# Filler matmuls that keep TensorE clocked up in the stalls of attention and at the start of the mixture

A Trainium2 kernel in raw Bass, reviewed for correctness before it was run.

## The reference

~~~python
import numpy as np
import jax
import jax.numpy as jnp
def _softmax(x, axis=-1):
    return jax.nn.softmax(x, axis=axis)
def _gelu(x):
    return jax.nn.gelu(x, approximate=True)
def _silu(x):
    return jax.nn.silu(x)
def _sigmoid(x):
    return jax.nn.sigmoid(x)
def _layernorm(x, axis=-1, eps=1e-05):
    m = jnp.mean(x, axis=axis, keepdims=True)
    v = jnp.var(x, axis=axis, keepdims=True)
    return (x - m) / jnp.sqrt(v + eps)
def _scatter_add(tgt, idx, src, axis=0):
    return tgt.at[idx].add(src)
def _segment_sum(src, seg, n):
    return jax.ops.segment_sum(src, seg, n)
kernel_name = 'mk_decoder_preln_d1_seqx_r8_d22f24'
def setup_inputs(seed: int=0):
    np.random.seed(seed)
    _w = jnp.asarray
    def _rec_inputs():
        import jax
        import jax.numpy as jnp
        _rk = jax.random.key(seed)
        x = 7.22e-05 + 1 * jax.random.normal(jax.random.fold_in(_rk, 1), (16, 128, 256), jnp.float32)
        _lenS = 128 - jax.random.randint(jax.random.fold_in(_rk, 7), (16,), 0, max(1, 128 // 4) + 1, jnp.int32)
        _lenS2 = 128 - jax.random.randint(jax.random.fold_in(_rk, 8), (16,), 0, max(1, 128 // 4) + 1, jnp.int32)
        _ctx_1024P = jax.random.normal(jax.random.fold_in(_rk, 11), (16, 16, 128), jnp.float32)
        _ctx_1024c = jax.random.dirichlet(jax.random.fold_in(_rk, 511), 0.3 * jnp.ones((16,), jnp.float32), (16, 128))
        _ctx_1024t = jnp.einsum('bsk,bkd->bsd', _ctx_1024c, _ctx_1024P)
        _ctx_1024t = _ctx_1024t * jax.lax.rsqrt(jnp.mean(jnp.square(_ctx_1024t)) + 1e-12) * 0.953939
        ctx_1024 = -1.39393e-06 + 0.999914 * (_ctx_1024t + 0.3 * jax.random.normal(jax.random.fold_in(_rk, 611), (16, 128, 128), jnp.float32))
        fside_BxSx2_0 = jax.random.uniform(jax.random.fold_in(_rk, 12), (16, 128, 2), jnp.float32, 0.0, 0.999707)
        return (x, ctx_1024, fside_BxSx2_0)
    x, ctx_1024, fside_BxSx2_0 = _rec_inputs()
    def _L0_attn_setup():
        import jax, jax.numpy as jnp
        import numpy as np
        H = 16
        D_MODEL = 256
        HEAD_DIM = D_MODEL // H
        B, S = (4, 256)
        key = jax.random.key(seed)
        ks = jax.random.split(key, 9)
        std = D_MODEL ** (-0.5)
        hidden_states = jax.random.normal(ks[0], (B, S, D_MODEL), dtype=jnp.float32)
        q_w = jax.random.normal(ks[1], (H * HEAD_DIM, D_MODEL), dtype=jnp.float32) * std
        k_w = jax.random.normal(ks[2], (HEAD_DIM, D_MODEL), dtype=jnp.float32) * std
        v_w = jax.random.normal(ks[3], (HEAD_DIM, D_MODEL), dtype=jnp.float32) * std
        o_w = jax.random.normal(ks[4], (D_MODEL, H * HEAD_DIM), dtype=jnp.float32) * std
        q_b = jnp.zeros((H * HEAD_DIM,), dtype=jnp.float32)
        k_b = jnp.zeros((HEAD_DIM,), dtype=jnp.float32)
        v_b = jnp.zeros((HEAD_DIM,), dtype=jnp.float32)
        o_b = jnp.zeros((D_MODEL,), dtype=jnp.float32)
        return {'hidden_states': hidden_states, 'q_w': q_w, 'q_b': q_b, 'k_w': k_w, 'k_b': k_b, 'v_w': v_w, 'v_b': v_b, 'o_w': o_w, 'o_b': o_b}
    _L0_attn_all = _L0_attn_setup()
    _L0_attn_in = {k: v for k, v in _L0_attn_all.items() if k in ('q_w', 'q_b', 'k_w', 'k_b', 'v_w', 'v_b', 'o_w', 'o_b')}
    del _L0_attn_all
    def _L0_xattn_setup():
        import jax, jax.numpy as jnp
        import numpy as np
        DIM = 256
        CTX_DIM = 128
        N_HEADS = 32
        HEAD_DIM = DIM // N_HEADS
        POS_DIM = 2
        B, N, CTXN = (2, 256, 256)
        ROPE_BASE = 10000.0
        def apply_axial_rope(x, pos):
            b, n, h, d = x.shape
            p = pos.shape[-1]
            dpa = d // p
            half = dpa // 2
            freqs = ROPE_BASE ** (-jnp.arange(half, dtype=x.dtype) / half)
            ang = pos[..., :, None] * freqs
            cos = jnp.cos(ang)[:, :, None, :, :]
            sin = jnp.sin(ang)[:, :, None, :, :]
            xr = x.reshape(b, n, h, p, half, 2)
            x1, x2 = (xr[..., 0], xr[..., 1])
            out = jnp.stack([x1 * cos - x2 * sin, x1 * sin + x2 * cos], axis=-1)
            return out.reshape(b, n, h, d)
        key = jax.random.key(seed)
        ks = jax.random.split(key, 8)
        x = jax.random.normal(ks[0], (B, N, DIM), jnp.float32)
        ctx = jax.random.normal(ks[1], (B, CTXN, CTX_DIM), jnp.float32)
        pos_map = jax.random.uniform(ks[2], (B, N, POS_DIM), jnp.float32)
        ctx_pos_map = jax.random.uniform(ks[3], (B, CTXN, POS_DIM), jnp.float32)
        Wq = jax.random.normal(ks[4], (DIM, DIM), jnp.float32) / np.sqrt(DIM)
        Wkv = jax.random.normal(ks[5], (CTX_DIM, 2 * DIM), jnp.float32) / np.sqrt(CTX_DIM)
        Wout = jax.random.normal(ks[6], (DIM, DIM), jnp.float32) / np.sqrt(DIM)
        bout = jnp.zeros((DIM,), jnp.float32)
        return {'x': x, 'ctx': ctx, 'pos_map': pos_map, 'ctx_pos_map': ctx_pos_map, 'Wq': Wq, 'Wkv': Wkv, 'Wout': Wout, 'bout': bout}
    _L0_xattn_all = _L0_xattn_setup()
    _L0_xattn_in = {k: v for k, v in _L0_xattn_all.items() if k in ('Wq', 'Wkv', 'Wout', 'bout')}
    del _L0_xattn_all
    def _L0_ffn_setup():
        import jax, jax.numpy as jnp
        import numpy as np
        B, S, H = (2, 256, 256)
        E, K = (16, 4)
        I_MOE, I_SH = (176, 704)
        key = jax.random.key(seed)
        ks = jax.random.split(key, 9)
        def w(k, shape, fan_in):
            return jax.random.normal(k, shape, jnp.float32) * fan_in ** (-0.5)
        return {'hidden_states': jax.random.normal(ks[0], (B, S, H), jnp.float32), 'router_w': w(ks[1], (E, H), H), 'w_gate': w(ks[2], (E, H, I_MOE), H), 'w_up': w(ks[3], (E, H, I_MOE), H), 'w_down': w(ks[4], (E, I_MOE, H), I_MOE), 'sh_gate': w(ks[5], (H, I_SH), H), 'sh_up': w(ks[6], (H, I_SH), H), 'sh_down': w(ks[7], (I_SH, H), I_SH), 'sh_gate_w': w(ks[8], (H, 1), H)}
    _L0_ffn_all = _L0_ffn_setup()
    _L0_ffn_in = {k: v for k, v in _L0_ffn_all.items() if k in ('router_w', 'w_gate', 'w_up', 'w_down', 'sh_gate', 'sh_up', 'sh_down', 'sh_gate_w')}
    del _L0_ffn_all
    return {'x': x, 'ctx_1024': ctx_1024, 'fside_BxSx2_0': fside_BxSx2_0, 'L0_attn_q_w': _L0_attn_in['q_w'], 'L0_attn_q_b': _L0_attn_in['q_b'], 'L0_attn_k_w': _L0_attn_in['k_w'], 'L0_attn_k_b': _L0_attn_in['k_b'], 'L0_attn_v_w': _L0_attn_in['v_w'], 'L0_attn_v_b': _L0_attn_in['v_b'], 'L0_attn_o_w': _L0_attn_in['o_w'], 'L0_attn_o_b': _L0_attn_in['o_b'], 'L0_xattn_Wq': _L0_xattn_in['Wq'], 'L0_xattn_Wkv': _L0_xattn_in['Wkv'], 'L0_xattn_Wout': _L0_xattn_in['Wout'], 'L0_xattn_bout': _L0_xattn_in['bout'], 'L0_ffn_router_w': _L0_ffn_in['router_w'], 'L0_ffn_w_gate': _L0_ffn_in['w_gate'], 'L0_ffn_w_up': _L0_ffn_in['w_up'], 'L0_ffn_w_down': _L0_ffn_in['w_down'], 'L0_ffn_sh_gate': _L0_ffn_in['sh_gate'], 'L0_ffn_sh_up': _L0_ffn_in['sh_up'], 'L0_ffn_sh_down': _L0_ffn_in['sh_down'], 'L0_ffn_sh_gate_w': _L0_ffn_in['sh_gate_w']}
def reference(x, ctx_1024, fside_BxSx2_0, L0_attn_q_w, L0_attn_q_b, L0_attn_k_w, L0_attn_k_b, L0_attn_v_w, L0_attn_v_b, L0_attn_o_w, L0_attn_o_b, L0_xattn_Wq, L0_xattn_Wkv, L0_xattn_Wout, L0_xattn_bout, L0_ffn_router_w, L0_ffn_w_gate, L0_ffn_w_up, L0_ffn_w_down, L0_ffn_sh_gate, L0_ffn_sh_up, L0_ffn_sh_down, L0_ffn_sh_gate_w):
    import jax
    import jax.numpy as jnp
    def _L0_attn_ref(hidden_states, q_w, q_b, k_w, k_b, v_w, v_b, o_w, o_b):
        import jax, jax.numpy as jnp
        import numpy as np
        H = 16
        D_MODEL = 256
        HEAD_DIM = D_MODEL // H
        B, S = (4, 256)
        b, s, _ = hidden_states.shape
        q = (hidden_states @ q_w.T + q_b).reshape(b, s, H, HEAD_DIM)
        k = hidden_states @ k_w.T + k_b
        v = hidden_states @ v_w.T + v_b
        scores = jnp.einsum('bqhd,bkd->bhqk', q, k) / HEAD_DIM ** 0.5
        causal = jnp.triu(jnp.ones((s, s), dtype=bool), k=1)
        scores = jnp.where(causal[None, None], -jnp.inf, scores)
        attn = jax.nn.softmax(scores.astype(jnp.float32), axis=-1).astype(q.dtype)
        out = jnp.einsum('bhqk,bkd->bqhd', attn, v).reshape(b, s, H * HEAD_DIM)
        return out @ o_w.T + o_b
    def _L0_xattn_ref(x, ctx, pos_map, ctx_pos_map, Wq, Wkv, Wout, bout):
        import jax, jax.numpy as jnp
        import numpy as np
        DIM = 256
        CTX_DIM = 128
        N_HEADS = 32
        HEAD_DIM = DIM // N_HEADS
        POS_DIM = 2
        B, N, CTXN = (2, 256, 256)
        ROPE_BASE = 10000.0
        def apply_axial_rope(x, pos):
            b, n, h, d = x.shape
            p = pos.shape[-1]
            dpa = d // p
            half = dpa // 2
            freqs = ROPE_BASE ** (-jnp.arange(half, dtype=x.dtype) / half)
            ang = pos[..., :, None] * freqs
            cos = jnp.cos(ang)[:, :, None, :, :]
            sin = jnp.sin(ang)[:, :, None, :, :]
            xr = x.reshape(b, n, h, p, half, 2)
            x1, x2 = (xr[..., 0], xr[..., 1])
            out = jnp.stack([x1 * cos - x2 * sin, x1 * sin + x2 * cos], axis=-1)
            return out.reshape(b, n, h, d)
        b, n, _ = x.shape
        ctx_n = ctx.shape[1]
        q = (x @ Wq).reshape(b, n, N_HEADS, HEAD_DIM)
        k, v = jnp.split(ctx @ Wkv, 2, axis=-1)
        k = k.reshape(b, ctx_n, N_HEADS, HEAD_DIM)
        v = v.reshape(b, ctx_n, N_HEADS, HEAD_DIM)
        q = apply_axial_rope(q, pos_map)
        k = apply_axial_rope(k, ctx_pos_map)
        scale = 1.0 / np.sqrt(HEAD_DIM).astype(np.float32)
        logits = jnp.einsum('bqhd,bkhd->bhqk', q, k) * scale
        w = jax.nn.softmax(logits, axis=-1)
        attn = jnp.einsum('bhqk,bkhd->bqhd', w, v)
        attn = attn.reshape(b, n, N_HEADS * HEAD_DIM)
        return attn @ Wout + bout
    def _L0_ffn_ref(hidden_states, router_w, w_gate, w_up, w_down, sh_gate, sh_up, sh_down, sh_gate_w):
        import jax, jax.numpy as jnp
        import numpy as np
        B, S, H = (2, 256, 256)
        E, K = (16, 4)
        I_MOE, I_SH = (176, 704)
        orig = hidden_states.shape
        h = hidden_states.reshape(-1, orig[-1])
        N = h.shape[0]
        logits = h @ router_w.T
        probs = jax.nn.softmax(logits.astype(jnp.float32), axis=-1)
        top_vals, top_idx = jax.lax.top_k(probs, K)
        top_vals = top_vals / jnp.maximum(top_vals.sum(-1, keepdims=True), 1e-09)
        top_vals = top_vals.astype(h.dtype)
        comb = jnp.zeros((N, E), h.dtype).at[jnp.arange(N)[:, None], top_idx].add(top_vals)
        g = jnp.einsum('nh,ehi->eni', h, w_gate)
        u = jnp.einsum('nh,ehi->eni', h, w_up)
        y = jnp.einsum('eni,eih->enh', jax.nn.silu(g) * u, w_down)
        routed = jnp.einsum('enh,ne->nh', y, comb)
        shared = jax.nn.silu(h @ sh_gate) * (h @ sh_up) @ sh_down
        sg = jax.nn.sigmoid(h @ sh_gate_w)
        return (routed + sg * shared).reshape(orig)
    x = x + _L0_attn_ref(_layernorm(x, axis=-1), L0_attn_q_w, L0_attn_q_b, L0_attn_k_w, L0_attn_k_b, L0_attn_v_w, L0_attn_v_b, L0_attn_o_w, L0_attn_o_b)
    x = x + _L0_xattn_ref(_layernorm(x, axis=-1), ctx_1024, fside_BxSx2_0, fside_BxSx2_0, L0_xattn_Wq, L0_xattn_Wkv, L0_xattn_Wout, L0_xattn_bout)
    x = x + _L0_ffn_ref(_layernorm(x, axis=-1), L0_ffn_router_w, L0_ffn_w_gate, L0_ffn_w_up, L0_ffn_w_down, L0_ffn_sh_gate, L0_ffn_sh_up, L0_ffn_sh_down, L0_ffn_sh_gate_w)
    return x
_drawn_inputs = setup_inputs
def setup_inputs(seed=0):
    import zlib
    import numpy as np
    out = dict(_drawn_inputs(seed))
    spreads = {'L0_attn_q_b': (0.0, 0.1),
     'L0_attn_k_b': (0.0, 0.1),
     'L0_attn_v_b': (0.0, 0.1),
     'L0_attn_o_b': (0.0, 0.1),
     'L0_xattn_bout': (0.0, 0.1)}
    factors = {}
    for name, (base, spread) in spreads.items():
        noise = np.random.default_rng([zlib.crc32(name.encode()), seed]).standard_normal(out[name].shape)
        drawn = base * np.exp(spread * noise) if base else spread * noise
        out[name] = jnp.asarray(drawn.astype(out[name].dtype))
    for name, factor in factors.items():
        out[name] = (out[name] * factor).astype(out[name].dtype)
    return out
~~~

## The kernel before

This version passed the check below.

Parts that the change does not touch are left out, as marked.

~~~python
from contextlib import ExitStack
import concourse.bass as bass
from concourse import mybir
F32 = mybir.dt.float32
F32R = mybir.dt.float32r
BF16 = mybir.dt.bfloat16
I32 = mybir.dt.int32
U32 = mybir.dt.uint32
ALU = mybir.AluOpType
ACT = mybir.ActivationFunctionType
AX = mybir.AxisListType
P = 128
NB = 16
D = 256
KC = D // P
UH = 16
HD_A = 16
HD_B = 8
NH_B = 32
CTX = 128
EPS = 1e-5
MASKED = -1e30
VW = 32
BEHIND = 19
NE, TOPK, FE = 16, 4, 176
NSH = 4
TOK = NB * P
TT = 512
NT = TOK // TT
FS = NSH * FE
NCH = -(-FS // P)
UNITS = NCH * NT
ET = 3
EARLY = ET * NCH
FD = FE // 2
NBLK = TOPK * TOK // P + NE - 1
WXW = 4 * FE + 2 * D
DX = D + NE
HC = 8
RING = 8
AHEAD_G = 6
RANK_AT, TABLE_AT, OUT_AT = 0, 3, 5
FREQ1 = 10000.0 ** -0.5
TWO_PI_HI = 6.28125
TWO_PI_LO = 2 * 3.141592653589793 - 6.28125
ROUND = 1.5 * 2 ** 23
PI_IN = 3.1415925
def need(eng, sem, value):
    if isinstance(value, int) and value <= 0:
        return
    eng.wait_ge(sem, value)
def by_strip(row):
    return row.rearrange("p (k i y d) -> p y k i d", k=2, i=4, y=2)
def prepare(nc, io, g, tmp):
    early = ExitStack()
    def sb(name, shape, dt=F32):
        return tmp.enter_context(nc.sbuf_tensor(name, shape, dt))
    def sem(name):
        g["spent"].append(early.enter_context(nc.semaphore(name)))
        return g["spent"][-1]
    qo_nat = sb("qo_nat", [P, 2, KC, D])
    kvr_nat = sb("kvr_nat", [NE + 1, 3, D])
    bias_row = sb("bias_row", [1, D + P])
    qb_dh = sb("qb_dh", [1, D])
    vb_row = sb("vb_row", [1, HD_A])
    vb_heads = sb("vb_heads", [1, P])
    vb_wide = sb("vb_wide", [P, P])
    one = sb("one", [1, 1])
    wq_nat = sb("wq_nat", [P, KC, D])
    pos = sb("pos", [P, NB, 2])
    ang = sb("ang", [P, 2, NB, 4])
    turns = sb("turns", [P, 2, NB * 4])
    trig = g["trig"]
    x, s1, mid, acc = g["x"], g["s1"], g["mid"], g["acc"]
    ident, nident, identb = g["ident"], g["nident"], g["identb"]
    q_in, o_in, kv_in, row_in, pos_in, ob_in, wb_in = (sem(n) for n in ("q_in", "o_in", "kv_in", "row_in", "pos_in", "ob_in", "wb_in"))
    cleared, built, consts = sem("cleared"), sem("built"), sem("consts")
    wT_done, wT_out, turned, trig_done = (sem(n) for n in ("wT_done", "wT_out", "turned", "trig_done"))
    permuted = sem("permuted")
    turned_row = sem("turned_row")
    g["ready"] = {"built": built, "consts": consts, "wT_out": wT_out, "permuted": permuted,
                  "wb_in": wb_in, "trig_done": trig_done}
    early.close()
    def sync(sp):
        for k in range(KC):
            sp.dma_start(qo_nat[:, 0, k], io["q_w"][P * k:P * k + P, :]).then_inc(q_in, 16)
        sp.dma_start(x[:, 0:4, :], io["x"][0:4].rearrange("b p d -> p b d")).then_inc(g["x_in"][0], 16)
        for i, name in enumerate(("k_w", "v_w", "router_w")):
            sp.dma_start(kvr_nat[0:UH, i], io[name]).then_inc(kv_in, 16)
        sp.dma_start(kvr_nat[NE:NE + 1, 2], io["sh_gate_w"].rearrange("k n -> n k")).then_inc(kv_in, 16)
        sp.dma_start(qo_nat[:, 1], io["o_w"].rearrange("(r p) n -> p r n", p=P)).then_inc(o_in, 16)
# ... lines 92 to 109 left out
    def gpsimd(pool):
# ... lines 111 to 114 left out
        nc.gpsimd.memset(nident[:], 0.0).then_inc(cleared, 1)
        nc.gpsimd.memset(g["mask_q"][:], 0.0).then_inc(cleared, 1)
        pool.wait_ge(cleared, 5)
        for t, v in ((ident, 1.0), (nident, -1.0)):
            nc.gpsimd.affine_select(out=t[:], in_=t[:], compare_op=ALU.not_equal, fill=v, base=0,
                                    pattern=[[-1, P]], channel_multiplier=1).then_inc(built, 1)
        nc.gpsimd.affine_select(out=g["mask_q"][:], in_=g["mask_q"][:], compare_op=ALU.is_ge, fill=MASKED, base=0,
                                pattern=[[0, 4], [-1, P]], channel_multiplier=1).then_inc(built, 1)
        pool.wait_ge(built, 1)
        nc.gpsimd.tensor_copy(identb[:], ident[:]).then_inc(built, 1)
        nc.gpsimd.memset(g["ln_eps"][:], EPS).then_inc(built, 1)
        nc.gpsimd.memset(g["zero"][:], 0.0).then_inc(built, 1)
        nc.gpsimd.memset(g["ln_pow"][:], -0.5).then_inc(built, 1)
        pool.wait_ge(built, 7)
    def vector(dve):
# ... lines 130 to 138 left out
        for k in range(KC):
            for r in range(2):
                nc.vector.tensor_copy(by_strip(g["wqT"][:, k, :])[:, r],
                                      s1[:, 0, P * (2 * k + r):P * (2 * k + r) + P].rearrange("p (k i d) -> p k i d", k=2, i=4)).then_inc(wT_out, 1)
        dve.wait_ge(wT_done, 2)
        dve.wait_ge(consts, 2)
# ... lines 145 to 153 left out
    def vector_out(dve):
        dve.wait_ge(wT_done, 4)
        nc.vector.tensor_copy(g["woT"][:].rearrange("p k n -> p (k n)"), s1[:, 1, :]).then_inc(wT_out, 1)
        dve.wait_ge(wT_done, 5)
        dve.wait_ge(ob_in, 32)
        nc.vector.tensor_tensor(g["ob"][:, 0, :], s1[:, 0, 0:D], g["ob"][:, 0, :], ALU.add).then_inc(wT_out, 1)
    def vector_trig(dve):
        dve.wait_ge(pos_in, 16)
# ... lines 162 to 187 left out
    def tensor(pe):
        pe.wait_ge(built, 2)
        pe.wait_ge(q_in, 32)
        for k in range(KC):
            for r in range(2):
                last = nc.tensor.transpose(s1[:, 0, P * (2 * k + r):P * (2 * k + r) + P], qo_nat[:, 0, r, P * k:P * k + P], ident[:])
        last.then_inc(wT_done, 1)
        pe.wait_ge(kv_in, 64)
# ... lines 196 to 203 left out
        for c in range(2):
            nc.tensor.matmul(acc[:, c:c + 1], qb_dh[:, P * c:P * c + P], one[:], start=True, stop=True)
        nc.tensor.matmul(acc[:, 3:4], vb_heads[:], one[:], start=True, stop=True)
        nc.tensor.matmul(acc[:, 2:3], bias_row[:, D:D + P], one[:], start=True, stop=True).then_inc(wT_done, 1)
    def tensor_out(pe):
        pe.wait_ge(o_in, 16)
        for k in range(KC):
            for r in range(2):
                last = nc.tensor.transpose(s1[:, 1, P * (2 * k + r):P * (2 * k + r) + P], qo_nat[:, 1, r, P * k:P * k + P], ident[:])
        last.then_inc(wT_done, 1)
        pe.wait_ge(turned_row, 3)
        pe.wait_ge(wT_out, 10)
        for k in range(KC):
            last = nc.tensor.matmul(s1[:, 0, 0:D], vb_wide[:], g["woT"][:, k, :], start=(k == 0), stop=(k == KC - 1))
        last.then_inc(wT_done, 1)
    return {"sync": sync, "scalar": scalar, "scalar_trig": scalar_trig, "gpsimd": gpsimd, "vector": vector, "vector_out": vector_out,
            "vector_trig": vector_trig, "vector_later": vector_later, "tensor": tensor, "tensor_out": tensor_out}
def self_attention(nc, g, tmp):
    def sb(name, shape, dt=F32):
        return tmp.enter_context(nc.sbuf_tensor(name, shape, dt))
    def sem(name):
        return tmp.enter_context(nc.semaphore(name))
    x, s1, s2, mid, acc = g["x"], g["s1"], g["s2"], g["mid"], g["acc"]
    SL, VS = 4, 8
    trig, wide, rope = g["trig"], g["wide"], g["rope"]
    qa = sb("a_q", [P, SL, 4, P])
    ka = sb("a_k", [P, SL, P])
    v = sb("a_v", [P, VS, VW])
    stats = sb("a_stats", [P, 2, 6])
# ... lines 233 to 243 left out
    oT = sb("a_oT", [P, 2, KC, P])
    stack_in = [sem(f"stack_in{i}") for i in range(SL)]
    mrow_in = [sem(f"mrow_in{i}") for i in range(2)]
    (init, ln_stats, ln_aggr, eps_done, rstd_done, xn_done, trx_done, xnT_done, proj_done, qkv_out, ob_added, s1_done, max_done,
# ... lines 248 to 252 left out
    FIRST, LAST = -7, NB + 1
# ... lines 254 to 263 left out
    def first_bank(i):
        return s2[:, 0, i, :] if i < 2 else s1[:, i - 2, :]
    def second_bank(i):
        return s2[:, i // 2, i % 2, :]
    def sync(sp, c):
        b = c + 1
        if there(b):
            sp.wait_ge(mT_out, b + 1)
            sp.dma_start(qa[HD_A:P:32, b % SL], mT[:, b % 2, :]).then_inc(mrow_in[b % 2], 16)
        b = c + 4
        if there(b):
            sp.wait_ge(qkv_out, b + 1)
            for i in range(4):
                sp.dma_start(qa[32 * i:32 * i + HD_A, b % SL, 2:4, :], qa[32 * i + HD_A:32 * i + 32, b % SL, 0:2, :]).then_inc(stack_in[b % SL], 16)
    def gpsimd(pool, c):
        for u in range(2):
# ... lines 280 to 296 left out
    def vector(dve, c):
        h = c + 2
        if there(h):
            need(dve, mT_done, h - 1)
            dve.wait_ge(s1_done, h + 1)
            nc.vector.tensor_reduce(mx[:, h % 2, 0:8], s2[:, 0].rearrange("p a (n k) -> p (a n) k", n=4), AX.X, ALU.max).then_inc(max_done, 1)
            nc.vector.tensor_reduce(mx[:, h % 2, 8:16], s1[:].rearrange("p a (n k) -> p (a n) k", n=4), AX.X, ALU.max).then_inc(max_done, 1)
        b = c - 2
        if there(b):
# ... lines 306 to 339 left out
    def scalar(act, c):
# ... lines 341 to 348 left out
        if there(b):
            act.wait_ge(mT_done, b + 1)
            if b >= 2:
                act.wait_ge(mrow_in[b % 2], 16 * (b // 2))
            nc.scalar.copy(mT[:, b % 2, :], s1[0:UH, 0, 0:P]).then_inc(mT_out, 1)
        exps(c, 1)
        b = c - 1
# ... lines 356 to 372 left out
        if there(b):
            act.wait_ge(proj_done, b + 1)
            need(act, s2_done, b - SL + 1)
            need(act, pv_done, b - VS + 1)
            if b == 0:
                act.wait_ge(init, 1)
                act.wait_ge(g["ready"]["wT_out"], 9)
            for k in range(KC):
                nc.scalar.activation(qa[:, b % SL, k, :], mid[:, P * k:P * k + P], ACT.Identity, bias=g["qkb"][:, k:k + 1])
            nc.scalar.activation(ka[:, b % SL, :], mid[:, 2 * P:3 * P], ACT.Identity, bias=g["qkb"][:, 2:3])
            nc.scalar.copy(v[:, b % VS, 0:HD_A], mid[:, 3 * P:3 * P + HD_A]).then_inc(qkv_out, 1)
    def tensor(pe, c):
        def shifted(b):
# ... lines 386 to 394 left out
            for i in range(4):
                rows = slice(32 * i, 32 * i + HD_A + 1)
                last = nc.tensor.matmul(second_bank(i), ka[rows, b % SL, :], qa[rows, b % SL], start=True, stop=True)
            last.then_inc(s2_done, 1)
        def turn_max(b):
            if not there(b):
                return
            pe.wait_ge(max_done, 2 * b + 2)
            nc.tensor.matmul(s1[:, 0, 0:P], mx[:, b % 2, :], g["nident"][:], start=True, stop=True).then_inc(mT_done, 1)
        def values(b):
            if not there(b):
# ... lines 406 to 408 left out
            for half in range(2):
                for n in range(4):
                    last = nc.tensor.matmul(acc[VW * n:VW * n + VW, 2 * P * half:2 * P * half + 2 * P], v[:, b % VS, :],
                                            pt[:, b % 2, n // 2, 4 * (n % 2) + 2 * half:4 * (n % 2) + 2 * half + 2, :], start=True, stop=True)
            last.then_inc(pv_done, 1)
        def scores(b, c):
            if not there(b):
                return
            pe.wait_ge(stack_in[b % SL], 16 * 4 * (b // SL + 1))
            if b == 0:
                pe.wait_ge(g["ready"]["built"], 7)
            if there(c):
                pe.wait_ge(exp_done, 2 * c + 1)
            for i in range(4):
                if i == 2:
                    if b == 0:
                        pe.wait_ge(g["ready"]["wT_out"], 11)
                    need(pe, max_done, 2 * b)
                    need(pe, mT_out, b)
                nc.tensor.matmul(first_bank(i), g["identb"][:], g["mask_q"][:], start=True, stop=False)
            for n in range(4):
                for i in range(4):
                    rows = slice(32 * i, 32 * i + HD_A)
                    last = nc.tensor.matmul(first_bank(i)[:, P * n:P * n + P], qa[rows, b % SL, n, :], ka[rows, b % SL, :], start=False, stop=(n == 3))
            last.then_inc(s1_done, 1)
        shifted(c)
        turn_max(c + 1)
        values(c - 1)
        for n in tables(c):
            pe.wait_ge(widened, 4 * n + 4)
            pe.wait_ge(qkv_out, upto(c + 3))
            for q in range(4):
                last = nc.tensor.transpose(mid[:, P * q:P * q + P], wide[:, n % 2, q, :], g["ident"][:])
            last.then_inc(tab_done, 1)
        scores(c + 2, c)
        b = c - 2
        if there(b):
            pe.wait_ge(o_normed, b + 1)
            if there(c):
                pe.wait_ge(exp_done, 2 * c + 2)
            for k in range(KC):
                last = nc.tensor.transpose(s2[:, 1, 1, P * k:P * k + P], o[:, b % 2, P * k:P * k + P], g["ident"][:])
            last.then_inc(trO_done, 1)
        b = c + 5
        if there(b):
            pe.wait_ge(xn_done, b + 1)
            if there(c):
                pe.wait_ge(exp_done, 2 * c + 2)
            need(pe, xnT_done, b)
            for k in range(KC):
                last = nc.tensor.transpose(s2[:, 1, 0, P * k:P * k + P], xn[:, b % 2, P * k:P * k + P], g["ident"][:])
            last.then_inc(trx_done, 1)
        b = c - 1
        if there(b):
            pe.wait_ge(sums_out, b + 1)
            for i in range(4):
                last = nc.tensor.transpose(acc[:, P * i:P * i + P], sums[:, P * i:P * i + P], g["ident"][:])
            last.then_inc(tb_done, 1)
        b = c - 2
        if there(b):
            pe.wait_ge(oT_done, b + 1)
            for k in range(KC):
                last = nc.tensor.matmul(s2[:, 1, 1, D:2 * D], oT[:, b % 2, k, :], g["woT"][:, k, :], start=(k == 0), stop=(k == KC - 1))
            last.then_inc(out_done, 1)
        b = c + 4
        if there(b):
            pe.wait_ge(xnT_done, b + 1)
            need(pe, qkv_out, b)
            need(pe, tab_out, min(c, 8))
            if b == 0:
                pe.wait_ge(g["ready"]["wT_out"], 9)
            for m in range(2):
                for k in range(KC):
                    nc.tensor.matmul(mid[:, P * m:P * m + P], g["wqT"][:, k, P * m:P * m + P], xnT[:, b % 2, k, :],
                                     start=(k == 0), stop=(k == KC - 1))
            for k in range(KC):
                nc.tensor.matmul(mid[:, 2 * P:3 * P], g["wkT"][:, k, :], xnT[:, b % 2, k, :], start=(k == 0), stop=(k == KC - 1))
            for k in range(KC):
                last = nc.tensor.matmul(mid[:, 3 * P:3 * P + HD_A], xnT[:, b % 2, k, :], g["wvT"][:, k, :], start=(k == 0), stop=(k == KC - 1))
            last.then_inc(proj_done, 1)
    return sync, gpsimd, vector, scalar, tensor
def cross_attention(nc, io, g, before, tmp):
    def sb(name, shape, dt=F32):
        return tmp.enter_context(nc.sbuf_tensor(name, shape, dt))
    def sem(name):
        return tmp.enter_context(nc.semaphore(name))
    x, s1, s2, mid, acc = g["x"], g["s1"], g["s2"], g["mid"], g["acc"]
    NH = 2 * NB
    SL = 4
    qk = sb("b_qk", [P, SL, 8, 2, P])
    rot = sb("b_rot", [P, 2, 2, 2, P])
    by_cos = sb("b_by_cos", [P, 2, 2, P])
    by_sin = sb("b_by_sin", [P, 2, 2, P])
    v = sb("b_v", [P, 2, 4, 2, 4, VW])
    stats = sb("b_stats", [P, 2, 6])
    mv = sb("b_mv", [P, 2, 2])
    rstd = sb("b_rstd", [P, 2, 2])
    xn = sb("b_xn", [P, 2, D])
# ... lines 507 to 520 left out
    oT = sb("b_oT", [P, 2, KC, P])
    qk_in = [sem(f"qk_in{i}") for i in range(SL)]
    mrow_in = [sem(f"b_mrow_in{i}") for i in range(2)]
    ctx_in = [sem(f"ctx_in{i}") for i in range(2)]
# ... lines 525 to 533 left out
    FIRST, LAST = -8, NH + 6
    STACK = 16 * 8
    g["cross"] = {"init": init, "zeroed": zeroed, "mx": mx, "qk": qk, "v": v, "xcT_done": xcT_done, "steps": (FIRST, LAST)}
    def half(h):
        return 0 <= h < NH
    def batch(n):
        return n // 2 if n % 2 == 0 and 0 <= n < NH else None
    def turned(c):
        return (c + 1) // 2 if c % 2 and -1 <= c < NH - 1 else None
    def columns(tile, b):
        return tile[b // 4][:, :, P * (b % 4):P * (b % 4) + P]
    def first_bank(i):
        return s2[:, 0, i, :] if i < 2 else s1[:, i - 2, :]
    def second_bank(i):
        return s2[:, i // 2, i % 2, :]
    def sync(sp, c):
# ... lines 550 to 561 left out
        if b is not None:
            sp.wait_ge(mT_out, b + 1)
            sp.dma_start(qk[HD_B:P:32, b % SL, :, 0, :], mT[:, b % 2, :]).then_inc(mrow_in[b % 2], 16)
        b = batch(c + 5)
        if b is not None:
            need(sp, s2_done, 2 * (b - SL) + 2)
            for part in range(2):
                sp.wait_ge(rot_done, 2 * b + part + 1)
                for i in range(4):
                    sp.dma_start(qk[32 * i + 4 * part:32 * i + 4 * part + 4, b % SL], rot[32 * i:32 * i + 32, b % 2, part]).then_inc(qk_in[b % SL], 16)
    def gpsimd(pool, c):
        b = batch(c + 8)
# ... lines 574 to 579 left out
        if b is not None:
            pool.wait_ge(cos_done, b + 1)
            pool.wait_ge(sin_done, b + 1)
            if b >= 2:
                pool.wait_ge(qk_in[(b - 2) % SL], STACK * ((b - 2) // SL + 1))
            nc.gpsimd.tensor_tensor(rot[:, b % 2, 0], by_cos[:, 0], by_sin[:, 1], ALU.subtract).then_inc(rot_done, 1)
            nc.gpsimd.tensor_tensor(rot[:, b % 2, 1], by_cos[:, 1], by_sin[:, 0], ALU.add).then_inc(rot_done, 1)
# ... lines 587 to 622 left out
    def vector_scores(dve, c):
        h = c + 3
        if half(h):
# ... lines 626 to 628 left out
            nc.vector.tensor_reduce(rows[:, 0:2], s2[:, 0].rearrange("p a (n k) -> p a n k", n=4), AX.X, ALU.max).then_inc(max_done, 1)
            nc.vector.tensor_reduce(rows[:, 2:4], s1[:].rearrange("p a (n k) -> p a n k", n=4), AX.X, ALU.max).then_inc(max_done, 1)
        b = batch(c - 2)
        if b is not None:
# ... lines 633 to 658 left out
    def scalar(act, c):
# ... lines 660 to 669 left out
        if b is not None:
            act.wait_ge(mT_done, b + 1)
            if b >= 2:
                act.wait_ge(mrow_in[b % 2], 16 * (b // 2))
            nc.scalar.copy(mT[:, b % 2, :], s1[0:NH_B, 0, 0:P]).then_inc(mT_out, 1)
        exps(c, 1)
        b = batch(c - 2)
# ... lines 677 to 713 left out
    def tensor(pe, c):
        def shifted(h):
# ... lines 716 to 719 left out
            pe.wait_ge(mrow_in[(h // 2) % 2], 16 * (h // 4 + 1))
            pe.wait_ge(max_done, 2 * min(h + 2, NH - 1) + 1)
            need(pe, exp_done, 2 * h)
            need(pe, v_out, min((h + 1) // 2, NB - 1) + 1)
            need(pe, xcT_done, min((h + 6) // 2, NB - 1) + 1)
            need(pe, oT_done, (h - 4) // 2 + 1)
            need(pe, e_full, 2 * ((h - 8) // 2 + 1))
            need(pe, e_logit_out, (h - 9) // 2 + 1)
            for n in range(4):
                for i in range(4):
                    rows = slice(32 * i, 32 * i + HD_B + 1)
                    pair = qk[rows, (h // 2) % SL, 2 * n + h % 2]
                    last = nc.tensor.matmul(second_bank(i)[:, P * n:P * n + P], pair[:, 1, :], pair[:, 0, :], start=(n == 0), stop=(n == 3))
            last.then_inc(s2_done, 1)
        def turn_max(b):
            if b is None:
                return
            pe.wait_ge(max_done, 4 * b + 4)
            nc.tensor.matmul(s1[:, 0, 0:P], mx[:, b % 2, :], g["nident"][:], start=True, stop=True).then_inc(mT_done, 1)
        def values(h):
            if not half(h):
                return
            b, u = h // 2, h % 2
            if h == 0:
                pe.wait_ge(before["o_normed"], NB)
            pe.wait_ge(exp_done, 2 * h + 2)
            if u == 0:
                need(pe, o_normed, b)
                pe.wait_ge(v_out, b + 1)
            for i in range(4):
                for n in range(4):
                    last = nc.tensor.matmul(acc[VW * n:VW * n + VW, P * i:P * i + P], v[:, b % 2, i, u, n, :], pt[:, u, i // 2, 4 * (i % 2) + n, :],
                                            start=(u == 0 and i == 0), stop=(u == 1 and i == 3))
            last.then_inc(pv_done, 1)
        def scores(h, c):
            if not half(h):
                return
            b, u = h // 2, h % 2
            if u == 0:
                pe.wait_ge(qk_in[b % SL], STACK * (b // SL + 1))
            if h == 0:
                pe.wait_ge(before["exp_done"], 2 * NB)
                pe.wait_ge(before["max_done"], 2 * NB)
                pe.wait_ge(before["mT_out"], NB)
            need(pe, max_done, 2 * h)
            need(pe, mT_out, h // 2)
            if half(c):
                pe.wait_ge(exp_done, 2 * c + 1)
            for n in range(4):
                for i in range(4):
                    pair = qk[32 * i:32 * i + HD_B, b % SL, 2 * n + u]
                    last = nc.tensor.matmul(first_bank(i)[:, P * n:P * n + P], pair[:, 0, :], pair[:, 1, :], start=(n == 0), stop=(n == 3))
            last.then_inc(s1_done, 1)
        shifted(c)
        turn_max(turned(c))
        values(c - 1)
        scores(c + 3, c)
        b = batch(c - 8)
        if b is not None:
            pe.wait_ge(e_full, 2 * b + 2)
            if half(c):
                pe.wait_ge(exp_done, 2 * c + 2)
            for k in range(KC):
                last = nc.tensor.matmul(s2[:, 1, 0, 3 * P:3 * P + NE + 1], xeT[:, b % 2, k, :], g["wr"][:, k, :], start=(k == 0), stop=(k == KC - 1))
            last.then_inc(e_logit_done, 1)
        b = batch(c + 2)
        if b is not None:
            if half(c):
                pe.wait_ge(exp_done, 2 * c + 2)
            pe.wait_ge(xcT_done, min((c + 6) // 2, NB - 1) + 1)
            nc.tensor.matmul(s2[:, 1, 0, 0:D], xcT[:, b % 4, KC, :], g["wkv"][:, D:2 * D], start=True, stop=True).then_inc(vp_done, 1)
        b = batch(c - 2)
        if b is not None:
            pe.wait_ge(sums_out, b + 1)
            for i in range(4):
                last = nc.tensor.transpose(acc[:, P * i:P * i + P], sums[:, P * i:P * i + P], g["ident"][:])
            last.then_inc(tb_done, 1)
        b = batch(c + 6)
        if b is not None:
            pe.wait_ge(xcT_done, b + 1)
            need(pe, x_added, (c - 4) // 2 + 1)
            if b == 0:
                pe.wait_ge(before["qkv_out"], NB)
                pe.wait_ge(g["ready"]["permuted"], 6)
                pe.wait_ge(g["ready"]["wb_in"], 48)
            for part in range(2):
                for k in range(KC):
                    nc.tensor.matmul(mid[:, 2 * P * part:2 * P * part + P], g["wqB"][:, k, part, :], xcT[:, b % 4, k, :], start=(k == 0), stop=(k == KC - 1))
                last = nc.tensor.matmul(mid[:, 2 * P * part + P:2 * P * part + 2 * P], g["wkB"][:, part, :], xcT[:, b % 4, KC, :], start=True, stop=True)
            last.then_inc(proj_done, 1)
        b = batch(c - 3)
        if b is not None:
            pe.wait_ge(o_normed, b + 1)
            if half(c):
                pe.wait_ge(exp_done, 2 * c + 2)
            for k in range(KC):
                last = nc.tensor.transpose(s2[:, 1, 1, P * k:P * k + P], o[:, b % 2, P * k:P * k + P], g["ident"][:])
            last.then_inc(trO_done, 1)
        b = batch(c - 7)
        if b is not None:
            pe.wait_ge(e_xn_done, b + 1)
            if half(c):
                pe.wait_ge(exp_done, 2 * c + 2)
            need(pe, e_full, 2 * b)
            for k in range(KC):
                last = nc.tensor.transpose(s2[:, 1, 1, D + P * k:D + P * k + P], xe[:, b % 2, P * k:P * k + P], g["ident"][:])
            last.then_inc(e_trx_done, 1)
        b = batch(c + 7)
        if b is not None:
            pe.wait_ge(xn_done, b + 1)
            pe.wait_ge(ctx_in[b % 2], 16 * (b // 2 + 1))
            if half(c):
                pe.wait_ge(exp_done, 2 * c + 2)
            if c < 0:
                pe.wait_ge(before["exp_done"], 2 * min(c + BEHIND + 1, NB))
                pe.wait_ge(before["xnT_done"], NB)
            need(pe, v_out, min((c + 1) // 2, NB - 1) + 1)
            for k in range(KC):
                nc.tensor.transpose(s2[:, 1, 0, P * k:P * k + P], xn[:, b % 2, P * k:P * k + P], g["ident"][:])
            nc.tensor.transpose(s2[:, 1, 0, 2 * P:3 * P], ctx[:, b % 2, :], g["ident"][:]).then_inc(trx_done, 1)
        b = batch(c - 3)
        if b is not None:
            pe.wait_ge(oT_done, b + 1)
            pe.wait_ge(sin_done, min((c + 5) // 2, NB - 1) + 1)
            for k in range(KC):
                last = nc.tensor.matmul(mid[:, 0:D], oT[:, b % 2, k, :], g["wout"][:, k, :], start=(k == 0), stop=(k == KC - 1))
            last.then_inc(out_done, 1)
    return sync, gpsimd, (vector, vector_scores), scalar, tensor
def attention(nc, io, g, tmp):
    ready = prepare(nc, io, g, tmp)
    own = self_attention(nc, g, tmp)
    a = g["self"]
    other = cross_attention(nc, io, g, a, tmp)
    b = g["cross"]
    first, last = a["steps"][0], b["steps"][1] + BEHIND
    def step(eng, n, t):
        if t <= a["steps"][1]:
            own[n](eng, t)
# ... lines 858 to 916 left out
def mixture(nc, io, g, out, tmp):
    def sb(name, shape, dt=F32):
        return tmp.enter_context(nc.sbuf_tensor(name, shape, dt))
    def sem(name):
        return tmp.enter_context(nc.semaphore(name))
    early, later = sb("routed_in", [P, ET * KC * TT]), sb("routed_out", [P, ET * KC * TT])
    x, ident, s1, s2, last2 = g["x"], g["ident"], g["s1"], g["s2"], g["last2"]
    BT = TT // P
    normed_rows, logits = g["normed_rows"], g["logits"]
    slot_rows = nc.dram_tensor("slot_rows", [TOPK * TOK + NBLK * P, D], F32, kind="Internal").ap()
# ... lines 927 to 1005 left out
    with nc.Block() as block:
# ... lines 1007 to 1105 left out
        def _(act):
# ... lines 1107 to 1113 left out
            def unit_out(u):
                r = rows_of(u)
                act.wait_ge(gate_done, u + 1)
                need(act, h_done, u - 1)
                nc.scalar.activation(sg[0:r, u % 2, :], s1[0:r, u % 2, :], ACT.Silu).then_inc(silu_done, 1)
                act.wait_ge(up_done, u + 1)
                need(act, h_lo, u - 1)
# ... lines 1121 to 1137 left out
            for i in range(NBLK + 3):
                if i < NBLK:
                    act.wait_ge(xt_done, i + 1)
                    need(act, gu_done, i - 1)
                    nc.scalar.copy(xT[:, i % 2, :], s1[:, i % 2, 0:D]).then_inc(xt_out, 1)
                n = i - 1
                if 0 <= n < NBLK:
# ... lines 1145 to 1278 left out
        def _(pe):
            def hidden(u):
# ... lines 1281 to 1283 left out
                need(pe, silu_done, u - 1)
                for w, ps, done in ((0, s1[0:r, u % 2, :], gate_done), (1, s2[0:r, u % 2, 0, :], up_done)):
                    if w == 1:
                        need(pe, up_out, u - 1)
                    for k in range(KC):
                        cols = slice(P * q, P * q + r)
                        nc.tensor.matmul(ps, sgu[:, w, k, 0, cols], xhi[t][:, k, :], start=(k == 0), stop=False)
                        nc.tensor.matmul(ps, sgu[:, w, k, 0, cols], xlo[t][:, k, :], start=False, stop=False)
                        last = nc.tensor.matmul(ps, sgu[:, w, k, 1, cols], xhi[t][:, k, :], start=False, stop=(k == KC - 1))
                    last.then_inc(done, 1)
            def down(u):
                t, q, r = u // NCH, u % NCH, rows_of(u)
                pe.wait_ge(h_lo, u + 1)
                if q == 0:
                    need(pe, acc_out, t)
                for i in range(BT):
                    ps = s2[:, i // 2, 1, D * (i % 2):D * (i % 2) + D]
                    cols = slice(P * i, P * i + P)
                    nc.tensor.matmul(ps, hhi[0:r, u % 2, cols], sd[0:r, q, 0, :], start=(q == 0 and i % 2 == 0), stop=False)
                    nc.tensor.matmul(ps, hlo[0:r, u % 2, cols], sd[0:r, q, 0, :], start=False, stop=False)
                    last = nc.tensor.matmul(ps, hhi[0:r, u % 2, cols], sd[0:r, q, 1, :], start=False, stop=(q == NCH - 1 and i % 2 == 1))
                last.then_inc(down_done, 1)
            def rank_sums():
                pe.wait_ge(chosen_done, 1)
                pe.wait_ge(consts, 9)
                nc.tensor.matmul(ranks, lower[:], chosen_b[:].rearrange("p b e -> p (b e)"), start=True, stop=False)
                for b in range(NB):
                    last = nc.tensor.matmul(last2[:, 0, NE * (b + 1):NE * (NB + 1)].rearrange("p (b e) -> p b e", e=NE), ones_b[:],
                                            chosen_b[:, b, :].unsqueeze(1).broadcast_to([P, NB - b, NE]), start=False, stop=(b == NB - 1))
                last.then_inc(ranks_done, 1)
            def table_part(grp):
                pe.wait_ge(hot_done, grp + 1)
                pe.wait_ge(r_exp, 2)
                for q in range(HC):
                    c = HC * grp + q
                    last = nc.tensor.matmul(table_ps, hot_r[:, grp % 3, q, :], hot_b[:, grp % 3, q].rearrange("p w n -> p (w n)"),
                                            start=(c == 0), stop=(c == TOPK * NB - 1))
                last.then_inc(hot_used, 1)
            for u in range(EARLY + 2):
                if u == RANK_AT:
                    rank_sums()
                if u < EARLY:
                    hidden(u)
                if TABLE_AT <= u < TABLE_AT + TOPK * NB // HC:
                    table_part(u - TABLE_AT)
                if u >= 2:
                    down(u - 2)
            def block_weights(i):
                return nc.tensor.value_load(expert_i[0:1, i:i + 1], min_val=0, max_val=NE - 1)
            pe.wait_ge(routing, 3)
            pe.wait_ge(silu_done, EARLY)
            pe.wait_ge(up_out, EARLY)
            pe.wait_ge(w_in, 16 * 18)
            for i in range(NBLK + 3):
                if i < NBLK:
                    pe.wait_ge(x_in[i % RING], 16 * (i // RING + 1))
                    need(pe, xt_out, i - 1)
                    for k in range(KC):
                        last = nc.tensor.transpose(s1[:, i % 2, P * k:P * k + P], xg[:, i % RING, P * k:P * k + P], ident[:])
                    last.then_inc(xt_done, 1)
                n = i - 1
                if 0 <= n < NBLK:
                    pe.wait_ge(xt_out, n + 1)
                    need(pe, h_e, n - 1)
                    e = block_weights(n)
                    for k in range(KC):
                        last = nc.tensor.matmul(s2[:, n % 2, 0, 0:2 * FE], xT[:, n % 2, P * k:P * k + P],
                                                wx[:, bass.ds(e, 1), 2 * FE * k:2 * FE * k + 2 * FE].rearrange("p a n -> p (a n)"), start=(k == 0), stop=(k == KC - 1))
                    last.then_inc(gu_done, 1)
                n = i - 2
                if 0 <= n < NBLK:
                    if n == 0:
                        pe.wait_ge(acc_out, ET)
                    pe.wait_ge(h_e, n + 1)
                    need(pe, ht_out, n - 1)
                    for k in range(2):
                        last = nc.tensor.transpose(s2[0:FD, n % 2, 1, P * k:P * k + P], hb[:, n % 2, FD * k:FD * k + FD], ident[:])
                    last.then_inc(ht_done, 1)
                n = i - 3
# ... lines 1363 to 1378 left out
def build(nc, io, out):
    with ExitStack() as ctx:
        def sb(name, shape, dt=F32):
            return ctx.enter_context(nc.sbuf_tensor(name, shape, dt))
        g = {
            "x": sb("x_sb", [P, NB, D]),
            "ident": sb("ident", [P, P]), "nident": sb("nident", [P, P]), "identb": sb("identb", [P, P], BF16),
            "ln_eps": sb("ln_eps", [P, 4]), "ln_pow": sb("ln_pow", [P, 4]), "zero": sb("zero", [P, 4]),
            "wr": sb("wr", [P, KC, NE + 1]),
            "s1": ctx.enter_context(nc.psum_tensor("s1", [P, 2, 512], F32)),
            "s2": ctx.enter_context(nc.psum_tensor("s2", [P, 2, 2, 512], F32)),
            "spent": [],
            "x_in": [ctx.enter_context(nc.semaphore(n)) for n in ("first_x_in", "rest_x_in")],
# ... lines 1392 to 1394 left out
        g["normed_rows"] = nc.dram_tensor("normed_rows", [TOK, DX], F32, kind="Internal").ap()
        first_half = ExitStack()
        early_hi = first_half.enter_context(nc.sbuf_tensor("early_hi", [P, ET, KC, TT], F32R))
        early_lo = first_half.enter_context(nc.sbuf_tensor("early_lo", [P, ET, KC, TT], F32R))
        g["xhi"] = [early_hi[:, t] if t < ET else late_hi[:, t - ET] for t in range(NT)]
        g["xlo"] = [early_lo[:, t] if t < ET else late_lo[:, t - ET] for t in range(NT)]
        last2 = ctx.enter_context(nc.psum_tensor("last2", [P, 2, 512], F32))
        g["last2"], g["mid"], g["acc"] = last2, last2[:, 0, :], last2[:, 1, :]
        with ExitStack() as att:
            def sa(name, shape, dt=F32):
                return att.enter_context(nc.sbuf_tensor(name, shape, dt))
            g.update({
# ... lines 1407 to 1411 left out
                "trig": sa("trig", [P, 2, NB, 4]), "wide": sa("wide", [P, 2, 4, P]),
                "mask_q": sa("mask_q", [P, 4, P], BF16),
            })
            with ExitStack() as tmp:
# ... lines 1416 to 1419 left out
_INS = [("x", "x"), ("ctx", "ctx_1024"), ("pos", "fside_BxSx2_0"), ("q_w", "L0_attn_q_w"), ("q_b", "L0_attn_q_b"),
# ... lines 1421 to 1426 left out
def kernel(**inputs):
# ... lines 1428 to 1433 left out
    for short, name in _INS:
        a = _np.ascontiguousarray(inputs[name])
        arrays[f"in_{short}"] = a
        io[short] = nc.dram_tensor(f"in_{short}", a.shape, _mybir.dt.from_np(a.dtype), kind="ExternalInput").ap()
    out = nc.dram_tensor("out_0", inputs["x"].shape, _mybir.dt.float32, kind="ExternalOutput").ap()
# ... lines 1439 to 1442 left out
~~~

## The change

TensorE falls back to half clock after a few microseconds without work, so the stretches where it waits on other engines make the following matmuls slow. A helper `keep_busy` issues throwaway bf16 matmuls of `identb` against `mask_q` into `s1[:, 1, :]`, a bank that is idle at the chosen moments. It is called at the tail of self-attention, at the head and tail of cross-attention, and before the shared-expert matmuls of the mixture. In the cross-attention `scores`, the wait on `qk_in` moves behind the filler, so the filler runs while the stacking DMAs land.

~~~diff
--- before.py
+++ after.py
@@ -50,8 +50,11 @@
         return
     eng.wait_ge(sem, value)
 def by_strip(row):
     return row.rearrange("p (k i y d) -> p y k i d", k=2, i=4, y=2)
+def keep_busy(nc, g, n):
+    for _ in range(n):
+        nc.tensor.matmul(g["s1"][:, 1, :], g["identb"][:], g["mask_q"][:].rearrange("p n k -> p (n k)"), start=True, stop=True)
 def prepare(nc, io, g, tmp):
     early = ExitStack()
     def sb(name, shape, dt=F32):
         return tmp.enter_context(nc.sbuf_tensor(name, shape, dt))
@@ -442,8 +445,10 @@
             last.then_inc(tab_done, 1)
         scores(c + 2, c)
         b = c - 2
         if there(b):
+            if c == NB - 2:
+                keep_busy(nc, g, 5)
             pe.wait_ge(o_normed, b + 1)
             if there(c):
                 pe.wait_ge(exp_done, 2 * c + 2)
             for k in range(KC):
@@ -465,8 +470,10 @@
                 last = nc.tensor.transpose(acc[:, P * i:P * i + P], sums[:, P * i:P * i + P], g["ident"][:])
             last.then_inc(tb_done, 1)
         b = c - 2
         if there(b):
+            if c in (NB - 2, NB - 1):
+                keep_busy(nc, g, 3)
             pe.wait_ge(oT_done, b + 1)
             for k in range(KC):
                 last = nc.tensor.matmul(s2[:, 1, 1, D:2 * D], oT[:, b % 2, k, :], g["woT"][:, k, :], start=(k == 0), stop=(k == KC - 1))
             last.then_inc(out_done, 1)
@@ -754,15 +761,17 @@
         def scores(h, c):
             if not half(h):
                 return
             b, u = h // 2, h % 2
-            if u == 0:
-                pe.wait_ge(qk_in[b % SL], STACK * (b // SL + 1))
             if h == 0:
                 pe.wait_ge(before["exp_done"], 2 * NB)
                 pe.wait_ge(before["max_done"], 2 * NB)
                 pe.wait_ge(before["mT_out"], NB)
             need(pe, max_done, 2 * h)
+            if c <= 2:
+                keep_busy(nc, g, 4)
+            if u == 0:
+                pe.wait_ge(qk_in[b % SL], STACK * (b // SL + 1))
             need(pe, mT_out, h // 2)
             if half(c):
                 pe.wait_ge(exp_done, 2 * c + 1)
             for n in range(4):
@@ -775,8 +784,10 @@
         values(c - 1)
         scores(c + 3, c)
         b = batch(c - 8)
         if b is not None:
+            if c >= NH - 2:
+                keep_busy(nc, g, 3)
             pe.wait_ge(e_full, 2 * b + 2)
             if half(c):
                 pe.wait_ge(exp_done, 2 * c + 2)
             for k in range(KC):
@@ -787,8 +798,10 @@
             if half(c):
                 pe.wait_ge(exp_done, 2 * c + 2)
             pe.wait_ge(xcT_done, min((c + 6) // 2, NB - 1) + 1)
             nc.tensor.matmul(s2[:, 1, 0, 0:D], xcT[:, b % 4, KC, :], g["wkv"][:, D:2 * D], start=True, stop=True).then_inc(vp_done, 1)
+        if c >= NH - 2:
+            keep_busy(nc, g, 3)
         b = batch(c - 2)
         if b is not None:
             pe.wait_ge(sums_out, b + 1)
             for i in range(4):
@@ -816,8 +829,10 @@
                 last = nc.tensor.transpose(s2[:, 1, 1, P * k:P * k + P], o[:, b % 2, P * k:P * k + P], g["ident"][:])
             last.then_inc(trO_done, 1)
         b = batch(c - 7)
         if b is not None:
+            if c >= NH - 2:
+                keep_busy(nc, g, 3)
             pe.wait_ge(e_xn_done, b + 1)
             if half(c):
                 pe.wait_ge(exp_done, 2 * c + 2)
             need(pe, e_full, 2 * b)
@@ -1318,11 +1333,14 @@
                     c = HC * grp + q
                     last = nc.tensor.matmul(table_ps, hot_r[:, grp % 3, q, :], hot_b[:, grp % 3, q].rearrange("p w n -> p (w n)"),
                                             start=(c == 0), stop=(c == TOPK * NB - 1))
                 last.then_inc(hot_used, 1)
+            keep_busy(nc, g, 16)
             for u in range(EARLY + 2):
                 if u == RANK_AT:
                     rank_sums()
+                if u == 0:
+                    keep_busy(nc, g, 16)
                 if u < EARLY:
                     hidden(u)
                 if TABLE_AT <= u < TABLE_AT + TOPK * NB // HC:
                     table_part(u - TABLE_AT)
~~~

## The check

The check is the build for the chip, then a run in the instruction-level simulator with its race detector on. The run must end, and the outputs must be finite and agree with the reference within bounds. The ways it can end:

A. it passes
B. a data race: two accesses to the same memory (SBUF, PSUM or DRAM) that nothing orders, a PSUM bank conflict among them
C. a semaphore race: a wait that different increments can meet, or an increment or clear that is not ordered with a wait and can change what the wait sees
D. deadlock or hang: instructions wait on each other for ever, whether the build finds the cycle, the simulator stops, or the run times out
E. NaN or inf turns up in an output or on the way
F. wrong values: finite, but they differ from the reference by more than the check allows
G. a read of memory that was never written or still holds another tile's data, or an access out of bounds
H. the build refuses the kernel: no space, an operand or instruction that the hardware rules do not allow, or a check of the builder such as low-precision accumulation
I. the chip stops the program with an error

## The review, before the run

Every filler matmul writes `s1[:, 1, :]` (one PSUM bank) and reads `identb` and `mask_q`. The risks are a reader of that bank, an open accumulation group in it, and the lifetime of the two operands.

**Self-attention tail.** The bank is `first_bank(3)`; DVE reads it in the second `max_done` reduce. At c = 14 `scores(16)` does nothing. Earlier in the same step `turn_max(15)` waits `max_done` ≥ 32, which covers all 16 batches, two increments each. The 5 + 3 fillers at c = 14 and the 3 at c = 15 come after that. The ACT copy into `mT` reads bank 0 only. With BEHIND = 19, cross-attention reaches `scores(0)` at t = 16. Safe.

**Cross-attention head.** For c = -3..2, h = 0..5. `need(pe, max_done, 2 * h)` stands before the filler, so both reduces of h-1 are finished. For h = 0, `before["max_done"]` ≥ 32 stands before it. The later `mT_out` wait guards bank 0, which the filler does not touch. Safe.

**Moved `qk_in` wait.** It still precedes the matmuls that read `qk`. Its threshold is unchanged, and no producer needs the filler. No new cycle and no changed count.

**Cross-attention tail.** The last scores are h = 31 at c = 28. At c = 29 `turn_max(15)` waits `max_done` ≥ 64, all of them. Fillers from c = 30 to 38 have the bank to themselves. Safe.

**Accumulation.** Each filler is a closed start/stop group. Later users of the bank begin with `start=(n == 0)` or `start=(k == 0)`, so no filler value survives. As the Trainium skill's PSUM page states, such a first matmul clears the bits over the bank and overwrites.

**Shapes and types.** Output is [128, 512] fp32, exactly one bank. Both operands are bf16, the pair already used for the mask matmul. The fillers add no semaphore increments.

**Mixture, PSUM side.** `hidden(1)` is the next writer of the bank, on the same engine. ACT reads it only after `gate_done`. Safe.

**Mixture, operand side: the place that deserves the least trust.** `identb` is allocated with `sb` on `ctx` and lives on. `"mask_q": sa("mask_q", [P, 4, P], BF16)` is allocated on `att`, beside `trig` and `wide`, which only attention uses. The closing lines of `build` are not shown, but a separate `att` stack makes sense only if it is released before `mixture`. `routed_in` and `routed_out` have exactly the sizes of `early_hi` and `early_lo`, which points to the same reuse of released space.

Rough addresses follow. `x` is 16 KiB, the late halves about 8 KiB, and the early halves 24 KiB. `att` then starts near 50 KiB, and `mask_q`, its last tensor, lies some 20 to 40 KiB further on. The mixture's own tensors start over from the released base. By their indexing, `wx` is about 76 KiB, `sgu` 22 KiB and `sd` 12 KiB, so they pass well over the old 1 KiB of `mask_q`.

The first `keep_busy(nc, g, 16)` runs at the top of the PE program with no wait. The second follows `rank_sums`, which waits only for routing results and constants. Weight DMAs, weight splits and routing work in the same block do not plausibly wait for these matmuls, which signal nothing. A write to the reused bytes would therefore be unordered with the PE reads.

The discarded result does not excuse this, because the race detector judges the read itself. The case is harmless only if those bytes fall in a tensor first written downstream of `hidden(0)`, such as `sg` or `hhi`, or if `att` is still open. Neither can be closed from the code shown.

If fp32 weight bytes were read as bf16, NaN could also appear.

Chances: A 20%, B 67%, C 1%, D 1%, E 3%, F 1%, G 5%, H 2%, I 0%.

Forecast: B

## The result

The version failed with a data race.

~~~text
RaceCondition: Single-core race (core 0)
WRITE(wx) without proper synchronization with prior op READ(mask_q) which is PE instruction #2877, but this WRITE is only synchronized with PE instructions through #2861. The current op is SDMA packets on HWDGE queue of SP (qSPDynamicHW) engines 0,1,2,3,4,5,6,7,8,9,10,11,12,13,14,15 (#282 on engine 0).
Prior Instruction I-9972 :  PE Matmult out=[dt.float32@s1_set+512:[[1024, 128], [1, 512]]] in=[dt.bfloat16@mask_q_set:[[512, 128], [1, 512]], dt.bfloat16@identb_set:[[128, 128], [1, 128]]] start_tensor_calc=True stop_tensor_calc=True tile_size=(128, 128) tile_position=(0, 0) 
Current Instruction I-6816 :  SP DMACopy out=[dt.float32@wx_set+7648:[[19456, 128], [1216, 6], [1, 176]]] in=[dt.float32@in_w_gate_set+292864:[[176, 128], [45056, 6], [1, 176]]] queue=qSPDynamicHW mode=Copy oob_is_err=True cce_op=AluOpType.bypass single_packet=False ant_dge_precooked=True  update:S[w_in2]+=16
~~~

## The repair

A later version passed the same check. Against the failing version:

~~~diff
--- before.py
+++ after.py
@@ -1328,24 +1328,21 @@
                 last.then_inc(ranks_done, 1)
             def table_part(grp):
                 pe.wait_ge(hot_done, grp + 1)
                 pe.wait_ge(r_exp, 2)
                 for q in range(HC):
                     c = HC * grp + q
                     last = nc.tensor.matmul(table_ps, hot_r[:, grp % 3, q, :], hot_b[:, grp % 3, q].rearrange("p w n -> p (w n)"),
                                             start=(c == 0), stop=(c == TOPK * NB - 1))
                 last.then_inc(hot_used, 1)
-            keep_busy(nc, g, 16)
             for u in range(EARLY + 2):
                 if u == RANK_AT:
                     rank_sums()
-                if u == 0:
-                    keep_busy(nc, g, 16)
                 if u < EARLY:
                     hidden(u)
                 if TABLE_AT <= u < TABLE_AT + TOPK * NB // HC:
                     table_part(u - TABLE_AT)
                 if u >= 2:
                     down(u - 2)
             def block_weights(i):
                 return nc.tensor.value_load(expert_i[0:1, i:i + 1], min_val=0, max_val=NE - 1)
             pe.wait_ge(routing, 3)
~~~

## Which parts matter

Each of these was run through the same check:

- only the part of the repair at lines 1337 to 1337 (from `keep_busy(nc, g, 16)`) of the failing version: failed with a data race ("RaceCondition: Single-core race (core 0) / READ(mask_q) without proper synchronization with prior op WRITE(wx) that updates w_in2 to 128, but this READ only waited on w_in2 >= 0. The prior op is SDMA packets on HWDGE queue of SP (qSPDynamicHW) engines 0,1,2,3,4,5,6,7,8,9,10,11,12,13,14,15 (#282 on engine 0). / Prior Instruction I-6816 :  SP DMACopy out=[dt.float32@wx_set+7648:[[19456, 128], [1216, 6], [1, 176]]] in=[dt.float32@in_w_gate_set+292864:[[176, 128], [45056, 6], [1, 176]]] queue=qSPDynamicHW mode=Copy oob_is_err=True cce_op=AluOpType.bypass sin")
- only the part of the repair at lines 1341 to 1342 (from `if u == 0:`) of the failing version: failed with a data race, as before

## Why

**The fault.** The two calls of `keep_busy(nc, g, 16)` in the mixture read `mask_q` after its SBUF has been handed to another tensor. Each filler takes `g["mask_q"][:].rearrange("p n k -> p (n k)")` as its moving operand. That tensor is allocated with the attention part: `"mask_q": sa("mask_q", [P, 4, P], BF16)`, where `sa` enters its tensors on the `att` stack. Once the mixture runs, at least some of those bytes belong to `wx`. The tool shows the overlap directly by pairing `WRITE(wx)` with `READ(mask_q)`.

**How the message comes about.** The first call stands at the head of the mixture's PE program, with no wait before it. The conflicting write is an SP DMA of expert weights. Its pattern has six steps of 1216 elements from `wx_set+7648`. Since 7648 = 6 × 1216 + 352, and `2 * FE * k` is 352 for k = 1, this is the second contraction half of `w_gate` for experts 6 to 11.

The DMA is ordered behind PE only "through #2861", while the read is #2877. The gap of 16 equals the number of fillers in the first call, so #2877 is probably the last of them and #2861 the last PE instruction the DMA was ordered behind. The message does not say which other instructions are numbered. The fillers carry no `then_inc`, so no DMA could wait on an increment of their own; it would have had to wait on something later in the PE program.

**The second call is a second fault of the same kind.** With only line 1337 removed, the race remains but reads the other way round: `READ(mask_q)` follows `WRITE(wx)`, and "this READ only waited on w_in2 >= 0". This fits the code order. `rank_sums()` runs first at `u == RANK_AT`, which is 0, and waits on `chosen_done` and `consts`. PE arrives later, when the weights are already being written, and nothing has made it wait for that DMA.

**The repair.** It deletes line 1337 and lines 1341 to 1342. Run alone, each deletion still fails with a data race, so both are needed. Together they pass. This removes the cause, because no use of `mask_q` by a filler remains in the mixture. It also gives up the warm-up there.

The other `keep_busy` calls, the helper itself and the moved `qk_in` wait stay in the passing version. Those calls and the moved wait have no part in this failure; the helper matters here through the `mask_q` operand it names.

A repair that keeps the warm-up would give the mixture's fillers an operand that lives through it, for example `identb`, which is allocated on `ctx`, at 128 columns per matmul. Not run.

**Not settled.** The lines that close `att` and the SP program that issues the DMA are not printed, so where the space is released and what that queue waits for come only from the message. The speed effect of any filler is not shown.

## On a chip

The same unordered access would exist on a chip, but the code suggests no wrong output: the filler result in `s1[:, 1, :]` is discarded, and `hidden(1)` starts that bank afresh with `start=(k == 0)`, which by the Trainium skill's PSUM page overwrites rather than adds. PE only reads the bytes, so `wx` itself is not damaged. No chip run is shown.

## The review in hindsight

The review was right in both letter and cause. The deciding step was asking for the lifetime of the filler's operands as well as of its output bank: "`"mask_q": sa("mask_q", [P, 4, P], BF16)` is allocated on `att`". It then sized the mixture's tensors, and its 76 KiB for `wx` agrees with the tool's row pitch of 19456 fp32 elements.

It also treated the two calls separately, the first with no wait and the second behind `rank_sums`. The part runs confirm that each call races by itself.

It left open whether `att` was closed and which tensor took the bytes. It said so, and those lines were left out. The places it cleared in self-attention and cross-attention all remain in the version that passed.

## What to carry to other kernels

When a helper that takes its operands from a shared dictionary is called in a new phase, check the allocation stack of every operand, not only the bank it writes. A read whose result is thrown away still counts as an access, and the race detector reports it when the bytes' new owner writes them with no order between the two. An instruction that signals nothing cannot be waited for by an increment of its own, so a later write into its operand has no order with it unless something else provides one. When several calls of one kind are added, treat each as a separate suspect: here, removing either one alone left a race.
